# ScalarE step prologue: order of the decay exponentials and the gate log-sigmoid

A Trainium2 kernel in raw Bass, reviewed for correctness before it was run.

## The reference

~~~python
import numpy as np
import jax
import jax.numpy as jnp
def _softmax(x, axis=-1):
    return jax.nn.softmax(x, axis=axis)
def _gelu(x):
    return jax.nn.gelu(x, approximate=True)
def _silu(x):
    return jax.nn.silu(x)
def _sigmoid(x):
    return jax.nn.sigmoid(x)
def _layernorm(x, axis=-1, eps=1e-05):
    m = jnp.mean(x, axis=axis, keepdims=True)
    v = jnp.var(x, axis=axis, keepdims=True)
    return (x - m) / jnp.sqrt(v + eps)
def _scatter_add(tgt, idx, src, axis=0):
    return tgt.at[idx].add(src)
def _segment_sum(src, seg, n):
    return jax.ops.segment_sum(src, seg, n)
kernel_name = 'mk_xattn_ffn_d1_seqx_r4_72a2ea'
def setup_inputs(seed: int=0):
    np.random.seed(seed)
    _w = jnp.asarray
    def _rec_inputs():
        import jax
        import jax.numpy as jnp
        _rk = jax.random.key(seed)
        x = -0.0002928 + 1 * jax.random.normal(jax.random.fold_in(_rk, 1), (32, 128, 256), jnp.float32)
        _lenS = 128 - jax.random.randint(jax.random.fold_in(_rk, 7), (32,), 0, max(1, 128 // 4) + 1, jnp.int32)
        _lenS2 = 128 - jax.random.randint(jax.random.fold_in(_rk, 8), (32,), 0, max(1, 128 // 4) + 1, jnp.int32)
        _ctx_1024P = jax.random.normal(jax.random.fold_in(_rk, 11), (32, 16, 256), jnp.float32)
        _ctx_1024c = jax.random.dirichlet(jax.random.fold_in(_rk, 511), 0.3 * jnp.ones((16,), jnp.float32), (32, 128))
        _ctx_1024t = jnp.einsum('bsk,bkd->bsd', _ctx_1024c, _ctx_1024P)
        _ctx_1024t = _ctx_1024t * jax.lax.rsqrt(jnp.mean(jnp.square(_ctx_1024t)) + 1e-12) * 0.953939
        ctx_1024 = -1.39393e-06 + 0.999914 * (_ctx_1024t + 0.3 * jax.random.normal(jax.random.fold_in(_rk, 611), (32, 128, 256), jnp.float32))
        return (x, ctx_1024)
    x, ctx_1024 = _rec_inputs()
    def _L0_xattn_setup():
        import jax, jax.numpy as jnp
        import numpy as np
        B, S, H, NH = (2, 512, 256, 4)
        DH = H // NH
        EPS = 1e-06
        def _parallel_stabilized(qh, kh, vh, ig, fg):
            log_fg = jax.nn.log_sigmoid(fg)
            cs = jnp.cumsum(log_fg, axis=2)
            ltr = jnp.tril(jnp.ones((qh.shape[2], qh.shape[2]), dtype=bool))
            log_fg_mat = jnp.where(ltr, cs - jnp.swapaxes(cs, 2, 3), -jnp.inf)
            log_D = log_fg_mat + jnp.swapaxes(ig, 2, 3)
            max_log_D = jnp.max(log_D, axis=-1, keepdims=True)
            D = jnp.exp(log_D - max_log_D)
            qk = jnp.einsum('bhsd,bhtd->bhst', qh, kh) / jnp.sqrt(jnp.float32(DH))
            C = qk * D
            normalizer = jnp.maximum(jnp.abs(jnp.sum(C, axis=-1, keepdims=True)), jnp.exp(-max_log_D))
            return jnp.einsum('bhst,bhtd->bhsd', C / (normalizer + EPS), vh)
        key = jax.random.key(seed)
        ks = jax.random.split(key, 6)
        q = jax.random.normal(ks[0], (B, S, H), dtype=jnp.float32)
        k = jax.random.normal(ks[1], (B, S, H), dtype=jnp.float32)
        v = jax.random.normal(ks[2], (B, S, H), dtype=jnp.float32)
        igate_kernel = jax.random.normal(ks[3], (3 * H, NH), dtype=jnp.float32) * 0.02
        fgate_kernel = jax.random.normal(ks[4], (3 * H, NH), dtype=jnp.float32) * 0.02
        igate_bias = jax.random.normal(ks[5], (NH,), dtype=jnp.float32) * 0.1
        fgate_bias = jnp.linspace(3.0, 6.0, NH, dtype=jnp.float32)
        outnorm_scale = jnp.ones((H,), dtype=jnp.float32)
        return {'q': q, 'k': k, 'v': v, 'igate_kernel': igate_kernel, 'igate_bias': igate_bias, 'fgate_kernel': fgate_kernel, 'fgate_bias': fgate_bias, 'outnorm_scale': outnorm_scale}
    _L0_xattn_all = _L0_xattn_setup()
    _L0_xattn_in = {k: v for k, v in _L0_xattn_all.items() if k in ('igate_kernel', 'igate_bias', 'fgate_kernel', 'fgate_bias', 'outnorm_scale')}
    del _L0_xattn_all
    def _L0_ffn_setup():
        import jax, jax.numpy as jnp
        import numpy as np
        N_EXPERTS = 8
        TOP_K = 2
        key = jax.random.key(seed)
        k1, k2, k3, k4 = jax.random.split(key, 4)
        B, T, C, H, E = (2, 512, 256, 1024, N_EXPERTS)
        x = jax.random.normal(k1, (B, T, C), dtype=jnp.float32)
        router_w = jax.random.normal(k2, (E, C), dtype=jnp.float32) * 0.02
        w1 = jax.random.normal(k3, (E, C, H), dtype=jnp.float32) * (1.0 / np.sqrt(C))
        w2 = jax.random.normal(k4, (E, H, C), dtype=jnp.float32) * (1.0 / np.sqrt(H))
        return {'x': x, 'router_w': router_w, 'w1': w1, 'w2': w2}
    _L0_ffn_all = _L0_ffn_setup()
    _L0_ffn_in = {k: v for k, v in _L0_ffn_all.items() if k in ('router_w', 'w1', 'w2')}
    del _L0_ffn_all
    return {'x': x, 'ctx_1024': ctx_1024, 'L0_xattn_igate_kernel': _L0_xattn_in['igate_kernel'], 'L0_xattn_igate_bias': _L0_xattn_in['igate_bias'], 'L0_xattn_fgate_kernel': _L0_xattn_in['fgate_kernel'], 'L0_xattn_fgate_bias': _L0_xattn_in['fgate_bias'], 'L0_xattn_outnorm_scale': _L0_xattn_in['outnorm_scale'], 'L0_ffn_router_w': _L0_ffn_in['router_w'], 'L0_ffn_w1': _L0_ffn_in['w1'], 'L0_ffn_w2': _L0_ffn_in['w2']}
def reference(x, ctx_1024, L0_xattn_igate_kernel, L0_xattn_igate_bias, L0_xattn_fgate_kernel, L0_xattn_fgate_bias, L0_xattn_outnorm_scale, L0_ffn_router_w, L0_ffn_w1, L0_ffn_w2):
    import jax
    import jax.numpy as jnp
    def _L0_xattn_ref(q, k, v, igate_kernel, igate_bias, fgate_kernel, fgate_bias, outnorm_scale):
        import jax, jax.numpy as jnp
        import numpy as np
        B, S, H, NH = (2, 512, 256, 4)
        DH = H // NH
        EPS = 1e-06
        def _parallel_stabilized(qh, kh, vh, ig, fg):
            log_fg = jax.nn.log_sigmoid(fg)
            cs = jnp.cumsum(log_fg, axis=2)
            ltr = jnp.tril(jnp.ones((qh.shape[2], qh.shape[2]), dtype=bool))
            log_fg_mat = jnp.where(ltr, cs - jnp.swapaxes(cs, 2, 3), -jnp.inf)
            log_D = log_fg_mat + jnp.swapaxes(ig, 2, 3)
            max_log_D = jnp.max(log_D, axis=-1, keepdims=True)
            D = jnp.exp(log_D - max_log_D)
            qk = jnp.einsum('bhsd,bhtd->bhst', qh, kh) / jnp.sqrt(jnp.float32(DH))
            C = qk * D
            normalizer = jnp.maximum(jnp.abs(jnp.sum(C, axis=-1, keepdims=True)), jnp.exp(-max_log_D))
            return jnp.einsum('bhst,bhtd->bhsd', C / (normalizer + EPS), vh)
        Bq, Sq, Hq = q.shape
        x = jnp.concatenate([q, k, v], axis=-1)
        ig = x @ igate_kernel + igate_bias
        fg = x @ fgate_kernel + fgate_bias
        ig = jnp.transpose(ig, (0, 2, 1))[..., None]
        fg = jnp.transpose(fg, (0, 2, 1))[..., None]
        qh = jnp.transpose(q.reshape(Bq, Sq, NH, DH), (0, 2, 1, 3))
        kh = jnp.transpose(k.reshape(Bq, Sq, NH, DH), (0, 2, 1, 3))
        vh = jnp.transpose(v.reshape(Bq, Sq, NH, DH), (0, 2, 1, 3))
        h = _parallel_stabilized(qh, kh, vh, ig, fg)
        mean = jnp.mean(h, axis=-1, keepdims=True)
        var = jnp.mean((h - mean) ** 2, axis=-1, keepdims=True)
        h_norm = (h - mean) * jax.lax.rsqrt(var + 1e-05)
        h_norm = h_norm * outnorm_scale.reshape(1, NH, 1, DH)
        out = jnp.transpose(h_norm, (0, 2, 1, 3)).reshape(Bq, Sq, Hq)
        return out
    def _L0_ffn_ref(x, router_w, w1, w2):
        import jax, jax.numpy as jnp
        import numpy as np
        N_EXPERTS = 8
        TOP_K = 2
        B, T, C = x.shape
        E = N_EXPERTS
        xf = x.reshape(-1, C)
        logits = jnp.einsum('nc,ec->ne', xf, router_w)
        probs = jax.nn.softmax(logits, axis=-1)
        top_w, top_i = jax.lax.top_k(probs, TOP_K)
        top_w = top_w / jnp.sum(top_w, axis=-1, keepdims=True)
        comb = jnp.einsum('nk,nke->ne', top_w, jax.nn.one_hot(top_i, E, dtype=xf.dtype))
        h = jax.nn.gelu(jnp.einsum('nc,ech->enh', xf, w1), approximate=False)
        y = jnp.einsum('enh,ehc->enc', h, w2)
        out = jnp.einsum('ne,enc->nc', comb, y)
        return out.reshape(B, T, C)
    x = x + _L0_xattn_ref(_layernorm(x, axis=-1), ctx_1024, ctx_1024, L0_xattn_igate_kernel, L0_xattn_igate_bias, L0_xattn_fgate_kernel, L0_xattn_fgate_bias, L0_xattn_outnorm_scale)
    x = x + _L0_ffn_ref(_layernorm(x, axis=-1), L0_ffn_router_w, L0_ffn_w1, L0_ffn_w2)
    return x
_drawn_inputs = setup_inputs
def setup_inputs(seed=0):
    import zlib
    import numpy as np
    out = dict(_drawn_inputs(seed))
    spreads = {'L0_xattn_outnorm_scale': (1.0, 0.2)}
    factors = {}
    for name, (base, spread) in spreads.items():
        noise = np.random.default_rng([zlib.crc32(name.encode()), seed]).standard_normal(out[name].shape)
        drawn = base * np.exp(spread * noise) if base else spread * noise
        out[name] = jnp.asarray(drawn.astype(out[name].dtype))
    for name, factor in factors.items():
        out[name] = (out[name] * factor).astype(out[name].dtype)
    return out
~~~

## The kernel before

This version passed the check below.

Parts that the change does not touch are left out, as marked.

~~~python
from contextlib import ExitStack
import numpy as np
import concourse.bass as bass
from concourse import mybir
ALU = mybir.AluOpType
ACT = mybir.ActivationFunctionType
AX = mybir.AxisListType
F32, F16, BF16 = mybir.dt.float32, mybir.dt.float16, mybir.dt.bfloat16
I32, U8 = mybir.dt.int32, mybir.dt.uint8
P = 128
NB, S, D = 32, 128, 256
NH, DH = 4, 64
NE, HID = 8, 1024
G = 4
NG = NB // G
NT = NB * S
CK = D // P
MK = HID // P
R = G * NH
GC = 3 * NH
ROW = D + 4
REGION = NT + P
PLACES = REGION // P
TILES = 2 * NT // P + NE - 1
PER = 8
LAST = NG - 1
LAG = 6
SLOTS = 8
TABLE = PER * (TILES // PER + 1)
XR, XT, HR, YO, RW = 3, 2, 3, 3, 6
SPARE = NE * REGION
WSCALE = 16.0
W1, W2 = CK * HID, MK * D
EXPERT = 2 * 2 * (W1 + W2)
EPS = 1e-5
NEG = -1e30
SPLIT = {(-2, 7): (0,), (-1, 1): (1,), (-1, 2): (2,), (-1, 4): (3,), (-1, 6): (4,),
         (0, 0): (5,), (0, 2): (6,), (0, 4): (7,), (0, 5): (8,), (0, 6): (9,), (0, 7): (10,),
         (1, 0): (11,), (1, 2): (12,), (1, 4): (13,), (1, 6): (14,), (1, 7): (15,)}
C_IDENT = 0
C_TRI = C_IDENT + P
C_W8 = C_TRI + P
C_EBASE = C_W8 + NE
C_FULL = C_EBASE + NE
C_PART = C_FULL + NB
C_TILE = C_PART + NB
C_POW = C_TILE + 3 * PER
C_TOK = C_POW + 3 * PER
C_LA = C_TOK + NB
C_LB = C_LA + 1
C_MM = C_LB + 1
C_RA = C_MM + 1
C_RB = C_RA + 1
C_F32 = C_RB + NH
B_IDENT = 0
B_MASK = B_IDENT + P
B_TRI = B_MASK + P
B_ONES = B_TRI + P
B_BASE = B_ONES + P
C_BF = B_BASE + NE
# ... lines 61 to 66 left out
def build(nc, x, ctx_n, ctx_t, gate_w_in, gate_b_in, gamma, rw_t, w1, w2, cf, cb, pad_rows, out):
    with ExitStack() as stack:
        def sb(name, shape, dt=F32):
            return stack.enter_context(nc.sbuf_tensor(name, shape, dt))
        def ps(name, shape, dt=F32):
            return stack.enter_context(nc.psum_tensor(name, shape, dt))
        def sem(name):
            return stack.enter_context(nc.semaphore(name))
        rows = nc.dram_tensor("rows", (SPARE + P, ROW), F32, kind="Internal").ap()
# ... lines 76 to 177 left out
        HB = [H0, H1]
        DB = [A0, A1, A2, A2]
        KB = [A0, A1]
        VB = [A2, A0, A1, A2]
        QB = [A2, A0]
        TB = [A1, A2]
        XP = XB[:, 0:CK * P]
        Y = YB[:, 0:D]
        YX = YB[:, D:2 * D]
        SF = SB[:, 0:G * GC]
        CS = SB[:, 64:64 + R]
        LG = SB[:, 96:96 + G * NE]
        RK = SB[:, 128:128 + G * NE]
        CN = SB[:, 160:160 + NE]
# ... lines 192 to 284 left out
        N_CST = 16 * 4
        NR = 10
        NM = 4
        NL = 18
# ... lines 289 to 523 left out
                pe.wait_ge(s_xr[i % XR], 16 * (i // XR + 1))
                after(pe, s_xth, i)
                after(pe, s_xtc, i)
                for j in range(CK):
                    mm = pe.transpose(XP[:, j * P:(j + 1) * P], xrow[i % XR][:, j * P:(j + 1) * P], ident)
                mm.then_inc(s_xtp, 1)
            words = {}
            def expert(i):
                if i // PER not in words:
                    words[i // PER] = pe.value_load(word[0:1, i // PER:i // PER + 1], min_val=0, max_val=8 ** PER - 1)
                return (words[i // PER] >> (3 * (i % PER))) & (NE - 1)
            experts = {}
            wbytes = wall[:, :, :].bitcast(U8).rearrange("p e n -> p (e n)")
            def weights(i, at, n):
                return wbytes[:, bass.ds(experts[i] * EXPERT + 2 * at, 2 * n)].bitcast(F16)
            def hidden(i, a):
                if a == 0:
                    if i == 0:
                        pe.wait_ge(s_wl, 2 * NE)
                        pe.wait_ge(s_wh, 2 * NE)
                    if i % PER == 0:
                        pe.wait_ge(s_tab, 2 * (min(i // PER, LAST - 1) + 1))
                    experts[i] = pe.snap(expert(i), min_val=0, max_val=NE - 1)
                    pe.wait_ge(s_xth, i + 1)
                    pe.wait_ge(s_xtc, i + 1)
                after(pe, s_gf, 2 * (i - 1) + a + 1)
                after(pe, s_gh, 2 * (i - 1) + a + 1)
                for m4 in range(4):
                    m = 4 * a + m4
                    o = HB[a][:, m4 * P:(m4 + 1) * P]
                    for c in range(CK):
                        hi = weights(i, c * HID + m * P, P)
                        lo = weights(i, W1 + c * HID + m * P, P)
                        pe.matmul(o, hi, xT[i % XT][:, c, :], start=(c == 0), stop=False)
                        pe.matmul(o, hi, xT[i % XT][:, CK + c, :], start=False, stop=False)
                        mm = pe.matmul(o, lo, xT[i % XT][:, c, :], start=False, stop=(c == CK - 1))
                mm.then_inc(s_h, 1)
            def output(i, a):
                q = (2 * i + a) % HR
                pe.wait_ge(s_gh, 2 * i + a + 1)
                pe.wait_ge(s_glo, 2 * i + a + 1)
                if a == 0:
                    after(pe, s_yo, i)
                for m4 in range(4):
                    w = 2 * W1 + (4 * a + m4) * 2 * D
                    pe.matmul(YB[:, :], gh[q][:, m4, :], weights(i, w, 2 * D), start=(a == 0 and m4 == 0), stop=False)
                    mm = pe.matmul(Y, gl[q][:, m4, :], weights(i, w, D), start=False, stop=(a == 1 and m4 == 3))
                mm.then_inc(s_m2, 1)
            def step(t, w, m, f, r):
                if w is not None:
                    if t == 0:
                        pe.wait_ge(s_cbf, 16)
                    logd(w, (0, 1, 2))
                if r is not None:
                    ranks(r)
                    if r > 0:
                        counts(r)
                for j in slots(t):
                    i = tile_of(t, j)
                    if live(i):
                        hidden(i, 0)
                    if live(i + 1):
                        tile_turn(i + 1)
                    if j == 0 and w is not None:
                        scores(w, 0)
                        logd(w, (3,))
                    if live(i - 1):
                        output(i - 1, 0)
                    if j == 0 and w is not None:
                        scores(w, 1)
                    if j == 1 and m is not None:
                        cumsum(m)
                    if j == 2 and m is not None:
                        decay_turn(m)
                    if j == 3 and m is not None:
                        max_turn(m)
                    if j == 4 and f is not None:
                        turn(f, 0)
                        turn(f, 1)
                    if j == 5 and w is not None:
                        router_turn(w, 0)
                    if j == 6 and w is not None:
                        logits(w)
                    if j == 7 and f is not None:
                        gates(f)
                    if live(i):
                        hidden(i, 1)
                    if j == 0 and w is not None:
                        values(w, 0)
                        values(w, 1)
                        values(w, 2)
                    if live(i - 1):
                        output(i - 1, 1)
                    if j == 0 and w is not None:
                        values(w, 3)
                    if j == 5 and w is not None:
                        router_turn(w, 1)
            steps(step)
        @block.scalar
        def _(act):
            act.preload_act_table_set("natural_log_exp_and_others")
            act.wait_ge(s_cst, N_CST)
            def x_norm(g, h):
                if h == 0:
                    act.wait_ge(s_nm1, g + 1)
                for b in range(2 * h, 2 * h + 2):
                    ins = act.activation(xin[:, b, :], xin[:, b, :], ACT.Identity, bias=nm1[:, b:b + 1],
                                         scale=rs1[:, b:b + 1])
                if h == 1:
                    ins.then_inc(s_xn, 1)
            def turned(g, h):
                act.wait_ge(s_tq, 2 * g + h + 1)
                if h == 0:
                    after(act, s_kq, 2 * (g - 1))
                    after(act, s_tb, NL * (g - 3))
                act.activation(qT[g % 2][:, 2 * h:2 * h + 2, :, :],
                               QB[h][:, :].rearrange("p (b j n) -> p b j n", b=2, j=CK), ACT.Copy
                               ).then_inc(s_qk, 1)
            def log_sigmoid(g):
                act.wait_ge(s_gb, g + 1)
                act.activation(ga[:, :, :], gsb[:, :, NH:2 * NH], ACT.Abs).then_inc(s_ga, 1)
                act.wait_ge(s_ga, g + 1)
                act.activation(ge[:, :, :], ga[:, :, :], ACT.Exp, scale=-1.0).then_inc(s_ge, 1)
                act.wait_ge(s_ge, g + 1)
                after(act, s_lf, g)
                act.activation(gl_[:, :, :], ge[:, :, :], ACT.Ln, bias=1.0).then_inc(s_gl, 1)
            def rows_left(g):
                act.wait_ge(s_scan, g + 1)
                after(act, s_d, 4 * g)
                act.activation(lA[:, :], A0[:, 0:P], ACT.Identity, bias=cst[:, C_LB:C_LB + 1],
                               scale=cst[:, C_LA:C_LA + 1]).then_inc(s_lA, 1)
            def floor(g):
                act.wait_ge(s_mm, g + 1)
                after(act, s_n, 5 * (g - 1) + 2)
                act.activation(en[:, :], mm_[:, :, :].rearrange("p b h -> p (b h)"), ACT.Exp, scale=-1.0
                               ).then_inc(s_en, 1)
            def decay(g, b):
                act.wait_ge(s_d, 4 * g + b + 1)
                if b == 0:
                    after(act, s_ss, g)
                    after(act, s_pv, 4 * (g - 1) + 2)
                if b == 2:
                    after(act, s_lg, g)
                act.activation(ct[b // 2][:, :, (b % 2) * 2 * P:(b % 2 + 1) * 2 * P],
                               DB[b][:, :].rearrange("p (a n) -> p a n", a=2), ACT.Exp).then_inc(s_dt, 1)
            def values(g, b):
                act.wait_ge(s_pv, 4 * g + b + 1)
                if b == 0:
                    after(act, s_x1, g)
                hd = VB[b][:, 0:NH * (DH + 1)].rearrange("p (h d) -> p h d", h=NH)
                act.activation(u[:, NH * b:NH * (b + 1), :], hd, ACT.Copy).then_inc(s_u, 1)
                if b == 0:
                    act.wait_ge(s_pv, 4 * g + 2)
                act.activation(sq[:, NH * b:NH * (b + 1), :], hd[:, :, 0:DH], ACT.Square).then_inc(s_sq, 1)
            def weights_high(half):
                e = half // 2
                act.wait_ge(s_w[half], 16)
                after(act, s_wl, half)
                if half % 2 == 0:
                    act.activation(wall[:, e, 0:W1], first_stage(e), ACT.Copy, scale=WSCALE).then_inc(s_wh, 1)
                else:
                    act.activation(wall[:, e, 2 * W1:].rearrange("p (m k n) -> p m k n", m=MK, k=2)[:, :, 0, :],
                                   second_stage(e).rearrange("p (m n) -> p m n", m=MK), ACT.Copy, scale=WSCALE
                                   ).then_inc(s_wh, 1)
            def x1_norm(g, h):
                if h == 0:
                    act.wait_ge(s_nm2, g + 1)
                    after(act, s_sc, 16 * 2 * G * g)
                for b in range(2 * h, 2 * h + 2):
                    ins = act.activation(rowb[:, b, 0:D], xres[:, b, :], ACT.Identity, bias=nm2[:, b:b + 1],
                                         scale=rs2[:, b:b + 1])
                ins.then_inc(s_xn2, 1)
            def router_turned(g, h):
                act.wait_ge(s_rt, 2 * g + h + 1)
                if h == 0:
                    act.wait_ge(s_pv, 4 * g + 4)
                act.activation(rT[:, 2 * h:2 * h + 2, :, :],
                               TB[h][:, :].rearrange("p (b j n) -> p b j n", b=2, j=CK), ACT.Copy).then_inc(s_rTc, 1)
            def gelu(i, a):
                act.wait_ge(s_h, 2 * i + a + 1)
                after(act, s_glo, 2 * (i - 1) + a + 1)
                act.activation(gf[a], HB[a][:, :], ACT.Gelu, scale=1.0 / WSCALE).then_inc(s_gf, 1)
                after(act, s_m2, 2 * i + a + 1 - HR)
                act.activation(gh[(2 * i + a) % HR][:, :, :], HB[a][:, :].rearrange("p (m n) -> p m n", m=4), ACT.Gelu,
                               scale=1.0 / WSCALE).then_inc(s_gh, 1)
            def tile_high(i):
                act.wait_ge(s_xtp, i + 1)
                after(act, s_h, 2 * (i - XT) + 2)
                act.activation(xT[i % XT][:, 0:CK, :], XP.rearrange("p (j n) -> p j n", j=CK), ACT.Copy
                               ).then_inc(s_xth, 1)
            def weigh(i):
                act.wait_ge(s_m2, 2 * i + 2)
                act.wait_ge(s_cw, i + 1)
                after(act, s_yo, i)
                act.activation(yx[:, :], YX, ACT.Copy, scale=cw[i % RW][:, :]).then_inc(s_yx, 1)
            def step(t, w, m, f, r):
                if w is not None:
                    if t > 2:
                        act.preload_act_table_set("natural_log_exp_and_others")
                    floor(w)
                    for b in range(G):
                        decay(w, b)
                if m is not None:
                    log_sigmoid(m)
                if w is not None and t > 1:
                    act.preload_act_table_set("gelu_and_others")
                for j in slots(t):
                    i = tile_of(t, j)
                    if live(i):
                        gelu(i, 0)
                    if j == 1 and w is not None:
                        values(w, 2)
                    if j == 3 and m is not None:
                        rows_left(m)
                    if j == 3 and f is not None:
                        x_norm(f, 0)
                    if live(i + 1):
                        tile_high(i + 1)
                    if j == 0 and w is not None:
                        values(w, 0)
                    if j == 4 and w is not None:
                        x1_norm(w, 0)
                    if live(i):
                        gelu(i, 1)
                    if live(i - 1):
                        weigh(i - 1)
                    if j == 0 and w is not None:
                        values(w, 1)
                    if j == 1 and w is not None:
                        values(w, 3)
                    if j == 3 and f is not None:
                        x_norm(f, 1)
                    if j == 4 and w is not None:
                        x1_norm(w, 1)
                    if j == 4 and f is not None:
                        turned(f, 0)
                        turned(f, 1)
                    if j == 5 and w is not None:
                        router_turned(w, 0)
                        router_turned(w, 1)
                    for half in SPLIT.get((t, j), ()):
                        weights_high(half)
            steps(step)
        @block.vector
        def _(dve):
            w8 = cst[:, C_W8:C_W8 + NE].unsqueeze(1).to_broadcast([P, G, NE])
            def spread(t):
                return t.unsqueeze(2).to_broadcast([P, G, NE])
            def x_stats(g):
                dve.wait_ge(s_x, 16 * (g + 1))
                for b in range(G):
                    dve.bn_stats(st1[:, b, :], xin[:, b, :]).then_inc(s_bn1, 1)
            def x_moments(g):
                after(dve, s_ve1, g)
                for b in range(G):
                    dve.wait_ge(s_bn1, G * g + b + 1)
                    dve.bn_aggr(mv1[:, b, :], st1[:, b, :]).then_inc(s_mv1, 1)
            def x_shift(g):
                dve.wait_ge(s_rs1, g + 1)
                after(dve, s_xn, g)
                dve.scalar_tensor_tensor(nm1[:, :], mv1[:, :, 0], -1.0, rs1[:, :], ALU.mult, ALU.mult
                                         ).then_inc(s_nm1, 1)
            def x1_stats(g):
                dve.wait_ge(s_x1, g + 1)
                for b in range(G):
                    dve.bn_stats(st2[:, b, :], xres[:, b, :]).then_inc(s_bn2, 1)
            def x1_moments(g):
                after(dve, s_ve2, g)
                for b in range(G):
                    dve.wait_ge(s_bn2, G * g + b + 1)
                    dve.bn_aggr(mv2[:, b, :], st2[:, b, :]).then_inc(s_mv2, 1)
            def x1_shift(g):
                dve.wait_ge(s_rs2, g + 1)
                after(dve, s_xn2, 2 * g)
                dve.scalar_tensor_tensor(nm2[:, :], mv2[:, :, 0], -1.0, rs2[:, :], ALU.mult, ALU.mult
                                         ).then_inc(s_nm2, 1)
            def head_norm(g):
                dve.wait_ge(s_hrs, g + 1)
                dve.tensor_tensor(u[:, :, 0:DH], u[:, :, 0:DH], hrs[:, :].unsqueeze(2).to_broadcast([P, R, DH]),
                                  ALU.mult).then_inc(s_hn, 1)
            def head_gamma(g):
                dve.wait_ge(s_hn, g + 1)
                hd = u[:, :, :].rearrange("p (b h) d -> p b h d", h=NH)[:, :, :, 0:DH]
                gm = gam[:, :].rearrange("p (h d) -> p h d", h=NH).unsqueeze(1).to_broadcast([P, G, NH, DH])
                dve.tensor_tensor(hd, hd, gm, ALU.mult).then_inc(s_tg, 1)
            def residual(g):
                dve.wait_ge(s_tg, g + 1)
                dve.wait_ge(s_xa, 16 * (g + 1))
                xg = xres[:, :, :].rearrange("p b (h d) -> p (b h) d", h=NH)
                dve.tensor_tensor(xg, xg, u[:, :, 0:DH], ALU.add).then_inc(s_x1, 1)
            def scores(g, h, par):
                dve.wait_ge(s_kq, 2 * g + h + 1)
                dve.scalar_tensor_tensor(ct[h][:, par, :], KB[par][:, :], DH ** -0.5, ct[h][:, par, :],
                                         ALU.mult, ALU.mult).then_inc(s_ct, 1)
            def weights_low(half):
                e = half // 2
                dve.wait_ge(s_wh, half + 1)
                if half % 2 == 0:
                    dve.scalar_tensor_tensor(wall[:, e, W1:2 * W1], first_stage(e), WSCALE, wall[:, e, 0:W1],
                                             ALU.mult, ALU.subtract).then_inc(s_wl, 1)
                else:
                    v = wall[:, e, 2 * W1:].rearrange("p (m k n) -> p m k n", m=MK, k=2)
                    dve.scalar_tensor_tensor(v[:, :, 1, :], second_stage(e).rearrange("p (m n) -> p m n", m=MK),
                                             WSCALE, v[:, :, 0, :], ALU.mult, ALU.subtract).then_inc(s_wl, 1)
            def gates_biased(g):
                dve.wait_ge(s_gt, g + 1)
                after(dve, s_lf, g)
                after(dve, s_ax, g)
                after(dve, s_ga, g)
                after(dve, s_vc, g)
                dve.tensor_tensor(gsb[:, :, :], SF.rearrange("p (b j) -> p b j", b=G), gate_b[:, :, :], ALU.add
                                  ).then_inc(s_gb, 1)
            def log_forget(g):
                dve.wait_ge(s_gb, g + 1)
                dve.wait_ge(s_gl, g + 1)
                after(dve, s_csp, g)
                dve.scalar_tensor_tensor(lf[:, :, :], gsb[:, :, NH:2 * NH], 0.0, gl_[:, :, :], ALU.min, ALU.subtract
                                         ).then_inc(s_lf, 1)
            def decay_in(g):
                dve.wait_ge(s_csp, g + 1)
                cs = CS.rearrange("p (b h) -> p b h", b=G)
                after(dve, s_lt, g)
                dve.tensor_tensor(at[:, :, 0:2 * NH].rearrange("p b (k h) -> p b k h", k=2),
                                  gsb[:, :, 0:NH].unsqueeze(2).to_broadcast([P, G, 2, NH]),
                                  cs.unsqueeze(2).to_broadcast([P, G, 2, NH]), ALU.subtract).then_inc(s_ax, 1)
                after(dve, s_mm, g)
                dve.tensor_copy(csb[:, :, :], cs).then_inc(s_csb, 1)
            def cummax(g):
                dve.wait_ge(s_lt, g + 1)
                after(dve, s_mt, g)
                after(dve, s_rM, g)
                dve.tensor_tensor_scan(ms[:, :], A0[:, 0:P], cst[:, C_MM:C_MM + 1].to_broadcast([P, P]), -3e38,
                                       ALU.max, ALU.mult).then_inc(s_scan, 1)
            def rows_right(g):
                dve.wait_ge(s_scan, g + 1)
                after(dve, s_d, 4 * g)
                dve.scalar_tensor_tensor(rM[:, :, :], ms[:, :].unsqueeze(1).to_broadcast([P, NH, P]),
                                         cst[:, C_RA:C_RA + 1],
                                         cst[:, C_RB:C_RB + NH].unsqueeze(2).to_broadcast([P, NH, P]),
                                         ALU.add, ALU.mult).then_inc(s_rM, 1)
            def max_token(g):
                dve.wait_ge(s_mt, g + 1)
                dve.wait_ge(s_csb, g + 1)
                after(dve, s_en, g)
                dve.tensor_tensor(mm_[:, :, :], A1[:, 0:P].rearrange("p (b j) -> p b j", b=G)[:, :, NH:2 * NH],
                                  csb[:, :, :], ALU.add).then_inc(s_mm, 1)
            def router(g, j):
                r = NR * g
                if j == 0:
                    dve.wait_ge(s_lg, g + 1)
                    dve.tensor_copy(lg[:, :, :], LG.rearrange("p (b e) -> p b e", b=G)).then_inc(s_lgc, 1)
                elif j == 1:
                    dve.wait_ge(s_lgc, g + 1)
                    dve.reduce_max(m1[:, :], lg[:, :, :], AX.X).then_inc(s_r, 1)
                elif j == 2:
                    dve.wait_ge(s_r, r + 1)
                    dve.tensor_tensor(eq[:, :, :], lg[:, :, :], spread(m1[:, :]), ALU.is_equal).then_inc(s_r, 1)
                elif j == 3:
                    dve.wait_ge(s_r, r + 2)
                    dve.tensor_tensor(key[:, :, :], eq[:, :, :], w8, ALU.mult).then_inc(s_r, 1)
                elif j == 4:
                    dve.wait_ge(s_r, r + 3)
                    dve.reduce_max(km1[:, :], key[:, :, :], AX.X).then_inc(s_r, 1)
                elif j == 5:
                    dve.wait_ge(s_r, r + 4)
                    dve.tensor_tensor(oh[:, 0, :, :], w8, spread(km1[:, :]), ALU.is_equal).then_inc(s_r, 1)
                elif j == 6:
                    dve.wait_ge(s_r, r + 5)
                    dve.scalar_tensor_tensor(lg2[:, :, :], oh[:, 0, :, :], -3e38, lg[:, :, :], ALU.mult, ALU.add
                                             ).then_inc(s_r, 1)
                elif j == 7:
                    dve.wait_ge(s_r, r + 6)
                    dve.reduce_max(m2[:, :], lg2[:, :, :], AX.X).then_inc(s_r, 1)
                elif j == 8:
                    dve.wait_ge(s_r, r + 7)
                    dve.tensor_tensor(eq[:, :, :], lg2[:, :, :], spread(m2[:, :]), ALU.is_equal).then_inc(s_r, 1)
                    after(dve, s_e21, g)
                    dve.tensor_tensor(d21[:, :], m2[:, :], m1[:, :], ALU.subtract).then_inc(s_d21, 1)
                elif j == 9:
                    dve.wait_ge(s_r, r + 8)
                    dve.tensor_tensor(key[:, :, :], eq[:, :, :], w8, ALU.mult).then_inc(s_r, 1)
                elif j == 10:
                    dve.wait_ge(s_r, r + 9)
                    dve.reduce_max(km2[:, :], key[:, :, :], AX.X).then_inc(s_r, 1)
                elif j == 11:
                    dve.wait_ge(s_r, r + 10)
                    dve.tensor_tensor(oh[:, 1, :, :], w8, spread(km2[:, :]), ALU.is_equal).then_inc(s_me, 1)
                elif j == 12:
                    dve.wait_ge(s_me, NM * g + 1)
                    dve.tensor_tensor(msk[g % 2][:, 1:G + 1, :], oh[:, 0, :, :], oh[:, 1, :, :], ALU.add
                                      ).then_inc(s_msk, 1)
                elif j == 13:
                    dve.wait_ge(s_msk, g + 1)
                    after(dve, s_rank, g)
                    with nc.allow_low_precision(reason="counts under 2048 are exact in 16 bits"):
                        dve.reduce_sum(msk[(g + 1) % 2][:, 0, :], msk[g % 2][:, :, :].rearrange("p b e -> p e b"),
                                       AX.X).then_inc(s_cum, 1)
            def slots_of(g):
                dve.wait_ge(s_rank, g + 1)
                after(dve, s_cnt, g)
                dve.tensor_tensor(sa[:, :, :, :].rearrange("p k b e -> p k (b e)"),
                                  oh[:, :, :, :].rearrange("p k b e -> p k (b e)"),
                                  RK.unsqueeze(1).to_broadcast([P, 2, G * NE]), ALU.mult).then_inc(s_sa, 1)
            def meta(g, j):
                if j == 0:
# ... lines 929 to 1273 left out
def kernel(**inputs):
# ... lines 1275 to 1278 left out
    for name, a in laid_out(inputs).items():
        a = np.ascontiguousarray(a)
        arrays[f"in_{name}"] = a
        args.append(nc.dram_tensor(f"in_{name}", a.shape, mybir.dt.from_np(a.dtype), kind="ExternalInput").ap())
    out = nc.dram_tensor("out", (NT + P, D), F32, kind="ExternalOutput").ap()
# ... lines 1284 to 1287 left out
~~~

## The change

At the head of each pipeline step, ScalarE exponentiates four decay matrices of group `w` and runs the log-sigmoid chain of the next group `m`. The fourth decay matrix reuses PSUM bank A2 and reaches TensorE's stream only after the first `hidden` and the first `scores`, so ScalarE would sit waiting for it. The three short gate activations are placed in that wait and the fourth decay follows them. All exponential and logarithm work still precedes the switch to the gelu table set.

~~~diff
--- before.py
+++ after.py
@@ -720,12 +720,14 @@
                 if w is not None:
                     if t > 2:
                         act.preload_act_table_set("natural_log_exp_and_others")
                     floor(w)
-                    for b in range(G):
+                    for b in range(G - 1):
                         decay(w, b)
                 if m is not None:
                     log_sigmoid(m)
+                if w is not None:
+                    decay(w, G - 1)
                 if w is not None and t > 1:
                     act.preload_act_table_set("gelu_and_others")
                 for j in slots(t):
                     i = tile_of(t, j)
~~~

## The check

The check is the build for the chip, then a run in the instruction-level simulator with its race detector on. The run must end, and the outputs must be finite and agree with the reference within bounds. The ways it can end:

A. it passes
B. a data race: two accesses to the same memory (SBUF, PSUM or DRAM) that nothing orders, a PSUM bank conflict among them
C. a semaphore race: a wait that different increments can meet, or an increment or clear that is not ordered with a wait and can change what the wait sees
D. deadlock or hang: instructions wait on each other for ever, whether the build finds the cycle, the simulator stops, or the run times out
E. NaN or inf turns up in an output or on the way
F. wrong values: finite, but they differ from the reference by more than the check allows
G. a read of memory that was never written or still holds another tile's data, or an access out of bounds
H. the build refuses the kernel: no space, an operand or instruction that the hardware rules do not allow, or a check of the builder such as low-precision accumulation
I. the chip stops the program with an error

## The review, before the run

**Order on ScalarE.** The old order was `floor(w)`, decays 0 to 3, `log_sigmoid(m)`, gelu preload. The new one is `floor(w)`, decays 0 to 2, `log_sigmoid(m)`, decay 3, gelu preload. With `m = w + 1`, the change can hurt in two ways. ScalarE may now block in `log_sigmoid(m)` before issuing decay 3. Also, `s_ga`, `s_ge` and `s_gl` no longer imply that decay 3 is done.

**Deadlock, the main risk.** `log_sigmoid(m)` waits for `s_gb >= m + 1` and `s_lf >= m`.
- `s_lf >= m` comes from `log_forget(m-1)`, one step back.
- `s_gb` comes from `gates_biased(m)` on VectorE, which needs `s_gt >= m + 1`. TensorE issues `gates(f)` at `j == 7` of the previous step, so that is already behind it.
- The other waits there (`s_lf`, `s_ax`, `s_ga`, `s_vc` at `m`) concern group `m-1`.
- A cycle needs VectorE to place `gates_biased(m)` behind something that needs decay 3.

VectorE's step function is not shown. The old version bounds it: ScalarE ran `log_sigmoid(m)` before `gelu(i, 0)` of slot 0. So `gates_biased(m)` had to precede any VectorE work on that gelu result, or the old program would already have hung in steps with live tiles. Only an order with something that needs decay 3 and then `gates_biased(m)`, both ahead of the slot's gelu work, would break. That would have held back every slot-0 gelu, so it is unlikely.

**TensorE side.** `logd(w, (3,))` reuses A2 (`DB = [A0, A1, A2, A2]`) and needs decay 2, with `s_dt = 4w + 3`. Decay 2 is still issued before the gates. `scores(w, 0)` needs A0 and A1, freed by decays 0 and 1. Nothing before `logd(w, 3)` needs `log_sigmoid(m)`; `cumsum(m)`, which needs `s_lf`, comes at `j == 1`.

**A2 and `ct[1]`.** Decay 3 still waits for `s_d >= 4w + 4` and raises `s_dt` to `4w + 4`. Its consumers are the VectorE multiply into `ct[1]` and the later `values(w, 0)` write to A2. VectorE's `scores` shows only a wait on `s_kq`, so old ordering through `s_gl` then `log_forget` is a fair suspicion. At `t = 7`, `w = 7` and `m` is None, so no `s_gl` increment exists. The old version was race-free there with the same consumer code, so the ordering must come through another path.

**Knowledge lost through `s_gl`.** VectorE formerly learned through it that TensorE had finished `logd(w, 3)` and all before it, ranks and counts included. Readers of those results use their own semaphores: `slots_of` waits `s_rank`, `decay_in` waits `s_csp`, `scores` waits `s_kq`. No visible reader loses its cover.

**Gate buffers.** `Abs` reads `gsb` after `s_gb`. `Exp` and `Ln` wait on `s_ga` and `s_ge`. `gl_` is rewritten only after `after(act, s_lf, g)`. Reuse of `ga` and `ge` is covered because `gates_biased(m)` waits for `log_forget(m-1)`, which waited for `Ln(m-1)`. None of this leaned on decay 3. The chain touches no PSUM, so it adds no bank conflict.

**Counts.** Each step still raises `s_dt` by four in batch order 0, 1, 2, 3, and `s_ga`, `s_ge`, `s_gl` by one each. ScalarE alone raises them in the visible code, and no threshold shifts.

**Edges.** At `t = -1`, `w` is None and only the gates run. At `t = 7`, `m` is None and decay 3 follows decay 2 directly, as before.

**Tables and values.** Decay 3 still runs before `preload_act_table_set("gelu_and_others")`. This saves table switches; the Trainium skill's ScalarE activation LUT page says a function missing from the active set gives wrong results without a fault, but that this is normally prevented by a load put before every activation that needs one. `Abs`, `Exp` and `Ln` already ran under the log-exp set. Operands and arithmetic are unchanged, so no new NaN or unwritten read arises.

The place deserving least trust is the unseen position of `gates_biased(m)` on VectorE.

A 88%, B 3%, C 1%, D 6%, E 0.5%, F 0.5%, G 0.5%, H 0.3%, I 0.2%

Forecast: A

## The result

The version failed with a data race.

~~~text
RaceCondition: Single-core race (core 0)
READ(ct1) without proper synchronization with prior op WRITE(ct1) which is Activation instruction #29, but this READ is only synchronized with Activation instructions through #28.
Prior Instruction I-14511 : ACT Activation wait:S[logd_summed]>=4 out=[dt.float32@ct1_set+256:[[1024, 128], [512, 2], [1, 256]]] in=[dt.float32@bank2_set:[[512, 128], [1, 512]], 0, 1, 0] func=ActivationFunctionType.Exp  update:S[decay_ready]++1
Current Instruction I-16260 : DVE TensorScalarPtr wait:S[kq_ready]>=2 out=[dt.float32@ct1_set:[[1024, 128], [1, 512]]] in=[dt.float32@bank0_set:[[512, 128], [1, 512]], 0.125, dt.float32@ct1_set:[[1024, 128], [1, 512]]] op0=AluOpType.mult reverse0=False op1=AluOpType.mult reverse1=False apply_transpose=False is_tensor_scalar_addr=False is_scalar_tensor_tensor=True is_tensor_tensor_scan=False negate_second_output=False  update:S[scores_ready]++1
~~~

## The repair

A later version passed the same check. Against the failing version:

~~~diff
--- before.py
+++ after.py
@@ -809,18 +809,20 @@
                 gm = gam[:, :].rearrange("p (h d) -> p h d", h=NH).unsqueeze(1).to_broadcast([P, G, NH, DH])
                 dve.tensor_tensor(hd, hd, gm, ALU.mult).then_inc(s_tg, 1)
             def residual(g):
                 dve.wait_ge(s_tg, g + 1)
                 dve.wait_ge(s_xa, 16 * (g + 1))
                 xg = xres[:, :, :].rearrange("p b (h d) -> p (b h) d", h=NH)
                 dve.tensor_tensor(xg, xg, u[:, :, 0:DH], ALU.add).then_inc(s_x1, 1)
             def scores(g, h, par):
                 dve.wait_ge(s_kq, 2 * g + h + 1)
+                if h == 1:
+                    dve.wait_ge(s_dt, 4 * g + 4)
                 dve.scalar_tensor_tensor(ct[h][:, par, :], KB[par][:, :], DH ** -0.5, ct[h][:, par, :],
                                          ALU.mult, ALU.mult).then_inc(s_ct, 1)
             def weights_low(half):
                 e = half // 2
                 dve.wait_ge(s_wh, half + 1)
                 if half % 2 == 0:
                     dve.scalar_tensor_tensor(wall[:, e, W1:2 * W1], first_stage(e), WSCALE, wall[:, e, 0:W1],
                                              ALU.mult, ALU.subtract).then_inc(s_wl, 1)
                 else:
~~~

## Why

**The two accesses.** The current instruction is VectorE's `scores`. It waits `kq_ready>=2`, and `dve.wait_ge(s_kq, 2 * g + h + 1)` gives 2 for `g = 0`, `h = 1`. It writes `ct1_set` at offset 0 and reads `bank0_set`, so `par` is 0.

The prior instruction waits `logd_summed>=4`. `act.wait_ge(s_d, 4 * g + b + 1)` gives 4 for `g = 0`, `b = 3`, which is `decay(0, 3)`. It writes columns 256 to 511 of both rows of `ct[1]`, and `scores` multiplies columns 0 to 511 of row 0 in place.

**Why `s_kq` does not cover it.** `KB = [A0, A1]` and `DB = [A0, A1, A2, A2]`. Score matmuls need A0 and A1 free, so `s_kq` can carry news of decays 0 and 1. TensorE can learn of decay 2 when it reuses A2 for `logd(w, (3,))`. Nothing in the score path touches A2 after decay 3, and the report confirms that `s_kq` does not carry it.

**What covered it before.** VectorE's `scores` had no wait on `s_dt`. The cover came from `log_forget`, which has `dve.wait_ge(s_gl, g + 1)`. In the old order the `Ln` that raises `s_gl` stood after decay 3 on ScalarE, so waiting for it also covered decay 3.

The tool's numbers fit. Take `m = t + 1`, `f = t + 2`, all eight slots run, and table preloads not counted:
- Step -2 has 4 `x_norm`, 2 `turned` and 1 weight half, which makes 7.
- Step -1 has 3 gate activations, 4 `x_norm`, 1 `rows_left`, 2 `turned` and 4 weight halves, which is 14 more and makes 21 in all.
- Step 0 has `floor` as 22, decays 0 to 2 as 23 to 25, `Abs`, `Exp` and `Ln` as 26 to 28, and decay 3 as 29.

So "only synchronized with Activation instructions through #28" says that VectorE had seen `Ln` and nothing later. In the old order decay 3 would be 26 and `Ln` 29, which covers it. The change moved the write from before the signal to after it.

**Why later steps need not show it.** `if w is not None and t > 1: act.preload_act_table_set("gelu_and_others")` implies that steps 0 and 1 run no gelu. In later steps with a live tile in slot 0 a gelu follows decay 3 on ScalarE, and waiting for it could supply the order. Steps 0 and 1 lack that path.

**The repair.** `if h == 1: dve.wait_ge(s_dt, 4 * g + 4)` waits on the semaphore that decay 3 itself raises (`decay_ready`). Visible code raises `s_dt` four times per group in batch order, so `4 * g + 4` is reached only after `decay(g, 3)`. This is a cure, because the consumer now waits for its real producer. Every other line of that diff is context. The new ScalarE order is kept, and the later version passed.

**Not settled.** VectorE's step function is left out, so `log_forget(1)` standing before `scores(0, 1, 0)` is inferred from the #28. The run gives one report, so whether step 1 or later steps also raced is not shown.

## On a chip

It could do harm. The Trainium skill's architecture overview says the engines run in parallel and that unsynchronised access to the same memory is a real hazard; here VectorE could multiply old bytes of `ct[1]`, or ScalarE's `Exp` could overwrite the product. Nothing shown tells whether the timing on silicon would ever lose this race.

## The review in hindsight

The review found the right suspicion and then closed it wrongly. It noted that "VectorE's `scores` shows only a wait on `s_kq`, so old ordering through `s_gl` then `log_forget` is a fair suspicion". It dismissed this with "The old version was race-free there with the same consumer code, so the ordering must come through another path."

That took a path available at `t = 7` and assumed it exists in every step. The visible `t > 1` on the gelu preload shows that steps 0 and 1 run no gelu, while step 7 may get its order from gelu signals issued after the decays. The early steps had to be checked on their own.

The later paragraph on `s_gl` weighs only what VectorE learned of TensorE's results, for which `s_kq` does cover `scores`. Its close, "No visible reader loses its cover", leaves out ScalarE's own write to `ct[1]`. Setting `KB = [A0, A1]` beside `DB = [A0, A1, A2, A2]` shows that the score banks say nothing of decay 3's read of A2. The absence of any visible VectorE wait on `s_dt` was the other sign. Deadlock was named the main risk, and B received 3%.

The position of `log_forget` on VectorE could not be read from the printed code, so certainty was not available. The early-step argument was.

## What to carry to other kernels

When an instruction moves later in an engine's stream, list every semaphore raised by the instructions it now follows: any consumer that learned of it through one of those has lost that path and needs another. Find each reader's wait on the producer's own semaphore; if there is none, the order was borrowed. Check warm-up, steady and drain steps separately, since a signal that orders two accesses in one may not exist in another. A wait on the producer's own increment, as in the repair, keeps its meaning under such a move as long as the increments of that semaphore keep their sequence; check also that the new wait closes no cycle.
